# A change to a kernel

A Trainium2 kernel in raw Bass. Each change is traced through the code before it is run; then its result is given, and at the end why.

## The inputs

From the reference program:

~~~python
kernel_name = 'mk_macaron_d1_jaxref_r4_a1d12e'
_drawn_inputs = setup_inputs
def setup_inputs(seed: int=0):
    np.random.seed(seed)
    _w = jnp.asarray
    def _L0_attn_setup():
        import jax, jax.numpy as jnp
        import numpy as np
        D_MODEL = 512
        key = jax.random.key(seed)
        kx, kw, kb = jax.random.split(key, 3)
        B, T, D = (4, 1024, D_MODEL)
        x = jax.random.normal(kx, (B, T, D), dtype=jnp.float32)
        scale = 1.0 / np.sqrt(D)
        W = jax.random.uniform(kw, (D, 3 * D), dtype=jnp.float32, minval=-scale, maxval=scale)
        b = jax.random.uniform(kb, (3 * D,), dtype=jnp.float32, minval=-scale, maxval=scale)
        return {'x': x, 'W': W, 'b': b}
    _L0_attn_in = _L0_attn_setup()
    def _L0_ffn_setup():
        import jax, jax.numpy as jnp
        import numpy as np
        EPS = 1e-06
        Q_B = 128.0
        def layer_norm(x):
            mean = jnp.mean(x, axis=-1, keepdims=True)
            var = jnp.var(x, axis=-1, keepdims=True)
            return (x - mean) / jnp.sqrt(var + EPS)
        def absmax_quant(x):
            gamma = jnp.max(jnp.abs(x), axis=-1, keepdims=True)
            x_hat = jnp.clip(x * Q_B / gamma, -Q_B + EPS, Q_B - EPS)
            return x_hat * gamma / Q_B
        def ternarize_weights(w):
            gamma = jnp.mean(jnp.abs(w))
            return jnp.sign(jnp.round(w / (gamma + EPS))) * gamma
        def bitlinear(x, w):
            xn = layer_norm(x)
            x_hat = xn + jax.lax.stop_gradient(absmax_quant(xn) - xn)
            w_hat = w + jax.lax.stop_gradient(ternarize_weights(w) - w)
            return jnp.einsum('bsd,od->bso', x_hat, w_hat)
        key = jax.random.key(seed)
        k1, k2, k3 = jax.random.split(key, 3)
        B, S, D = (4, 512, 512)
        x = jax.random.normal(k1, (B, S, D), dtype=jnp.float32)
        w_fc = jax.random.normal(k2, (4 * D, D), dtype=jnp.float32) / np.sqrt(D)
        w_proj = jax.random.normal(k3, (D, 4 * D), dtype=jnp.float32) / np.sqrt(4 * D)
        return {'x': x, 'w_fc': w_fc, 'w_proj': w_proj}
    _L0_ffn_in = _L0_ffn_setup()
    _d = {'L0_attn_x': _L0_attn_in['x'], 'L0_attn_W': _L0_attn_in['W'], 'L0_attn_b': _L0_attn_in['b'], 'L0_ffn_w_fc': _L0_ffn_in['w_fc'], 'L0_ffn_w_proj': _L0_ffn_in['w_proj']}
    _x0 = _d['L0_attn_x']
    _d['L0_attn_x'] = jax.random.normal(jax.random.fold_in(jax.random.key(seed), 1), (2, 2048, 512), dtype=_x0.dtype)
    del _x0
    return _d
def setup_inputs(seed=0):
    import zlib
    import numpy as np
    out = dict(_drawn_inputs(seed))
    spreads = {}
    factors = {'L0_attn_b': 8.0}
    for name, (base, spread) in spreads.items():
        noise = np.random.default_rng([zlib.crc32(name.encode()), seed]).standard_normal(out[name].shape)
        drawn = base * np.exp(spread * noise) if base else spread * noise
        out[name] = jnp.asarray(drawn.astype(out[name].dtype))
    for name, factor in factors.items():
        out[name] = (out[name] * factor).astype(out[name].dtype)
    return out
~~~

## The kernel

This version passes the check below. Parts that the changes do not touch are left out, as marked.

~~~python
from contextlib import ExitStack
import concourse.bass as bass
from concourse import mybir
F32 = mybir.dt.float32
F16 = mybir.dt.float16
ALU = mybir.AluOpType
ACT = mybir.ActivationFunctionType
AX = mybir.AxisListType
P = 128
EPS_LN = 1e-5
EPS_BIT = 1e-6
# ... lines 12 to 17 stand in the diff
        return
    eng.wait_ge(sem, value)
def macaron_kernel(nc, x, WT, W, b, wfT, wpT, out):
    NB, T, D = x.shape
    F = wfT.shape[1]
    DC = D // P
    FB = F // P
    SUB = 4
    TOK = SUB * P
    NT = NB * T // TOK
    TPB = T // TOK
    RING = 4
    LAG = 4
    STEPS = FB
# ... lines 32 to 39 left out
    with ExitStack() as ctx:
        def sb(name, shape, dt=F32):
            return ctx.enter_context(nc.sbuf_tensor(name, shape, dt))
        def sem(name):
            return ctx.enter_context(nc.semaphore(name))
        X = sb("X", [P, NS, D])
        wf = sb("wf", [P, DC, F], F16)
        wp = sb("wp", [P, FB, D], F16)
        xT = sb("xT", [P, 2, DC, TOK], F16)
        qT = sb("qT", [P, 2, 2, DC, P], F16)
        G2 = sb("G2", [P, LAG, 2, TOK], F16)
        U = sb("U", [P, 2, 2, DC, D], F16)
        sq = sb("sq", [P, RING, TOK])
        Gacc = sb("Gacc", [P, DC, D])
        acc1 = sb("acc1", [P, TOK])
        acc2 = sb("acc2", [P, TOK])
        Tsum = sb("Tsum", [P, D])
        SB = sb("SB", [P, 2, D])
        Srow, Brow = SB[:, 0, :], SB[:, 1, :]
        ones32 = sb("ones32", [P, P])
        ones16 = sb("ones16", [P, P], F16)
        id32 = sb("id32", [P, P])
        id16 = sb("id16", [P, P], F16)
        scratch = sb("scratch", [P, 10240])
        def region(a, n, dt=F32):
            r = scratch[:, a:a + n]
            return r.bitcast(dt) if dt != F32 else r
        hl = region(0, 2048, F16).rearrange("p (h s d) -> p h s d", h=2, s=SUB)
# ... lines 68 to 73 stand in the diff
        more = region(8192, 1024).rearrange("p (r t) -> p r t", r=2)
        mu_sum = [sums[:, 3, :], more[:, 0, :], more[:, 1, :]]
        qT32 = qT[:].rearrange("p a h c t -> p (a h c t)").bitcast(F32)
        mu_term = [qT32[:, 0:512], qT32[:, 512:1024], region(9728, 512)]
        Wst = [region(a, 1536).rearrange("p (j d) -> p j d", j=3) for a in (2048, 0)]
        GH = region(6144, 2048, F16).rearrange("p (h c d) -> p h c d", h=2, c=DC)
        term = [region(a, 512) for a in (3584, 1536, 9216)]
        low16 = SB[:].rearrange("p j d -> p (j d)").bitcast(F16).rearrange("p (s d) -> p s d", d=D)
        wf_st = X[:, 4 * SUB:8 * SUB, :].rearrange("p (c s) d -> p c (s d)", c=DC)
        wp_st = [X[:, 2 * SUB:4 * SUB, :], region(2048, 4096).rearrange("p (c d) -> p c d", d=D)]
        WT_st = X[:, 4 * SUB:6 * SUB, :]
        ut = region(4096, 2048, F16).rearrange("p (r h d) -> p r h d", r=4, h=2)
        def small(name, *shape):
            return sb(name, [P, *shape])
        st = small("st", SUB, 6)
        stA = small("stA", SUB, 6)
        mF, msum, mdif, vsum, vdif, vtot = (small(n, SUB) for n in ("mF", "msum", "mdif", "vsum", "vdif", "vtot"))
        mA, nbF = small("mA", SUB), small("nbF", SUB)
# ... lines 92 to 105 stand in the diff
        red = small("red", 24)
        k1, q1, k2, q2, kk, qq, kv, prod, ip, scol, bsc, sc2 = (
            small(n, DC) for n in ("k1", "q1", "k2", "q2", "kk", "qq", "kv", "prod", "ip", "scol", "bsc", "sc2"))
        diag = sb("diag", [P, 2, 4, P])
        def bank(name):
            return ctx.enter_context(nc.psum_tensor(name, [P, 512], F32))
        H = [bank("H0"), bank("H1")]
        A = [bank(f"A{s}") for s in range(SUB)]
        S = [bank("S0"), bank("S1")]
        QB = S + H
        s_x = [sem(f"x_loaded{t}") for t in range(NT)]
        s_wf = [sem(f"wf_loaded{c}") for c in range(DC)]
        s_wp = [sem(f"wp_loaded{c}") for c in range(4)]
        s_WT, s_b = sem("WT_loaded"), sem("b_loaded")
        s_wst = [sem("Wchunk_loaded0"), sem("Wchunk_loaded1")]
        out_stored = sem("out_stored")
        const_ready = sem("const_ready")
        abs_dve, abs_act = sem("abs_dve"), sem("abs_act")
        total_ready = sem("total_ready")
        scal = sem("scalars_chain")
        thr_f = sem("thr_f")
        low_ready = sem("mask_ready")
        tern_f, tern_p = sem("tern_f"), sem("tern_p")
        tsum_ready, tsum_saved = sem("tsum_ready"), sem("tsum_saved")
        u_chain, u_scale, u_hi, u_lo, u_ready, u_saved = (
            sem(n) for n in ("u_chain", "u_scale", "u_hi", "u_lo", "u_transposed", "u_saved"))
        ln_stat, ln_aggr, ln_pre, ln_pow, ln_r, ln_v, ln_hi, ln_lo = (
            {k: sem(f"{n}{k}") for k in "FAQ"} for n in
            ("ln_stat", "ln_aggr", "ln_pre", "ln_pow", "ln_r", "ln_v", "ln_hi", "ln_lo"))
        ln_mean = {k: sem(f"ln_mean{k}") for k in "FA"}
        t_ready, t_saved = sem("t_ready"), sem("t_saved")
# ... lines 137 to 142 stand in the diff
        mu_saved = sem("mu_saved")
        qt_ready, qt_saved, q_ready, q_mul, q_add, q_saved = (
            sem(n) for n in ("qt_ready", "qt_saved", "q_ready", "q_mul", "q_add", "q_saved"))
        g_hi, g_lo, g_zero, gt_ready, gt_saved = (sem(n) for n in ("g_hi", "g_lo", "g_zero", "gt_ready", "gt_saved"))
        gu_ready, gu_saved, qd, red_ready, red_chain, s_pow, s_diag, s_row, s_saved = (
            sem(n) for n in ("gu_ready", "gu_saved", "quad_chain", "red_ready", "red_chain",
                             "s_pow", "s_diag", "s_row", "s_saved"))
# ... lines 150 to 156 stand in the diff
        @block.sync
        def _(sp):
            def load_x(t):
                sp.dma_start(X[:, t * SUB:(t + 1) * SUB, :],
                             x_v[:, t * SUB:(t + 1) * SUB, :]).then_inc(s_x[t], 16)
            load_x(0)
            for c in range(DC):
                sp.dma_start(wf_st[:, c, :], wf_v[:, c, :]).then_inc(s_wf[c], 16)
            for c in range(4):
                sp.dma_start(wp_st[c // 2][:, 4 * (c % 2):4 * (c % 2) + 4, :],
                             wp_v[:, 4 * c:4 * c + 4, :]).then_inc(s_wp[c], 16)
            with nc.allow_non_contiguous_dma(reason="the bias, one element per partition"):
# ... lines 169 to 171 left out
            sp.dma_start(WT_st, WT_v[:, 0:8, :]).then_inc(s_WT, 16)
# ... lines 173 to 200 left out
        def _(pool):
            nc.gpsimd.memset(half[:], -0.5).then_inc(const_ready, 1)
            nc.gpsimd.memset(ones32[:], 1.0).then_inc(const_ready, 1)
            nc.gpsimd.memset(ones16[:], 1.0).then_inc(const_ready, 1)
# ... lines 205 to 213 left out
            def tile(n, gram, nxt, with_q=False):
                for b in range(STEPS):
                    if b:
                        pool.wait_ge(gelu_done, FB * n + b + 1)
                        if b > 1:
                            pool.wait_ge(acc_one, (FB - 1) * n + b - 1)
                        nc.gpsimd.tensor_tensor(acc1[:], acc1[:] if b > 1 else gf[:, 0, :], gf[:, b % RING, :],
                                                ALU.add).then_inc(acc_one, 1)
# ... lines 222 to 225 left out
                rsqrt(pwP, veP, post_pre, post_pow, n)
            def quad(o):
                for g in range(1, DC):
                    for i in range(3):
# ... lines 230 to 232 left out
                        nc.gpsimd.tensor_tensor(mu_sum[i], mu_sum[i], mu_term[i], ALU.add).then_inc(mw_ready, 1)
# ... lines 234 to 251 left out
        def _(pe):
            def transposes(i, k, src, sm_lo, dst_bank, done, chunk=0):
                ps = dst_bank[:].bitcast(F16).rearrange("p (h c t) -> p h c t", h=2, c=DC)
                pe.wait_ge(sm_lo, SUB * k + i + 1)
                for h in range(2):
                    for c in range(DC):
                        last = nc.tensor.transpose(ps[:, h, c, :], src[:, h, i, c * P:(c + 1) * P], id16[:])
                last.then_inc(done, 1)
            def fc(n, b):
                B = FB * n + b
                wait(pe, gelu_done, B - 1)
                for c in range(DC):
                    for h in range(2):
                        last = nc.tensor.matmul(H[b % 2][:], wf[:, c, b * P:(b + 1) * P], xT[:, h, c, :],
                                                start=(c == 0 and h == 0), stop=(c == DC - 1 and h == 1))
                last.then_inc(h_ready, 1)
            def proj(n, b):
                pe.wait_ge(lo_done, FB * n + b + 1)
                if b == 0:
                    wait(pe, x_sub, SUB * n)
                for s in range(SUB):
                    for h in range(2):
                        last = nc.tensor.matmul(A[s][:], G2[:, b % LAG, h, s * P:(s + 1) * P], wp[:, b, :],
                                                start=(b == 0 and h == 0), stop=(b == FB - 1 and h == 1))
                    if b == FB - 1:
                        last.then_inc(p_sub, 1)
                if b < FB - 1:
                    last.then_inc(proj_done, 1)
            def gram(n, m):
# ... lines 281 to 287 left out
                g = S[m % 2]
                for s in range(SUB):
                    for i, (l, r) in enumerate(((0, 0), (0, 1), (1, 0))):
                        last = nc.tensor.matmul(g[:, 0:w], hlA[:, l, s, m * P:(m + 1) * P],
                                                hlA[:, r, s, m * P:D],
                                                start=(s == 0 and i == 0), stop=(s == SUB - 1 and i == 2))
                if m == DC - 1:
                    for c in range(DC):
                        for s in range(SUB):
                            for h in range(2):
                                last = nc.tensor.matmul(g[:, 256 + c:257 + c], hlA[:, h, s, c * P:(c + 1) * P],
                                                        ones16[:, 0:1], start=(s == 0 and h == 0),
                                                        stop=(s == SUB - 1 and h == 1))
                last.then_inc(gram_ready, 1)
            def q_transpose(n, s):
                m = n - (NT - 1)
                if s >= 2:
                    pe.wait_ge(q_mul, SUB * m + s - 1)
                transposes(s, m, hlQ, ln_lo["Q"], S[s % 2], qt_ready)
            def q_product(n, s):
                m = n - (NT - 1)
                pe.wait_ge(qt_saved, SUB * m + s + 1)
                for c in range(DC):
                    for i, (l, r) in enumerate(((0, 0), (0, 1), (1, 0))):
                        last = nc.tensor.matmul(S[s % 2][:], qT[:, s % 2, l, c, :], U[:, 0, r, c, :],
                                                start=(c == 0 and i == 0), stop=(c == DC - 1 and i == 2))
                last.then_inc(q_ready, 1)
            n_has_q = [False]
# ... lines 316 to 322 stand in the diff
                for b in range(LAG):
                    if b == 0:
                        pe.wait_ge(t_saved, SUB * (n + 1))
                    if hooks:
                        hooks(b)
                    fc(n, b)
                    if with_q and b in (1, 2):
                        q_product(n, b - 1)
                for b in range(LAG, STEPS):
                    if hooks:
                        hooks(b)
# ... lines 334 to 346 left out
                for i in range(SUB):
# ... lines 348 to 351 left out
                    proj(n, FB - LAG + i)
                    if nxt and i < 2:
                        if i == 0:
                            if with_gram:
                                pe.wait_ge(gram_saved, DC * n)
                            if with_q:
                                pe.wait_ge(q_mul, SUB * (n - (NT - 2)))
                            if hooks:
                                pe.wait_ge(tsum_saved, 1)
                        else:
                            pe.wait_ge(gelu_done, FB * (n + 1))
# ... lines 363 to 381 stand in the diff
                    for i in range(DC - 1):
                        for j in range(i + 1, DC):
                            last = nc.tensor.transpose(ps[:, k * P:(k + 1) * P], GH[:, h, i, j * P:(j + 1) * P],
                                                       id16[:])
                            k += 1
                    last.then_inc(gt_ready, 1)
                for g in range(DC):
                    m = DC - 1 - g
                    if g == 1:
                        pe.wait_ge(gt_saved, 2 * (o + 1))
                    for j, r in ((1, 0), (0, 1)):
# ... lines 393 to 395 left out
                        for c in reversed(range(DC)) if g else range(DC):
                            first_c = DC - 1 if g else 0
                            last_c = DC - 1 - first_c
                            for i, (l, h) in enumerate(((0, 0), (0, 1), (1, 0))):
                                last = nc.tensor.matmul(QB[r][:], GH[:, l, c, m * P:(m + 1) * P], U[:, j, h, c, :],
                                                        start=(c == first_c and i == 0),
                                                        stop=(c == last_c and i == 2))
                        last.then_inc(gu_ready, 1)
                for r in (3, 4, 5, 0, 1, 2):
                    if r == 3:
                        pe.wait_ge(gu_saved, 2 * (DC * o + 2) + 2)
                        pe.wait_ge(mw_ready, 3 * (DC - 1) * (o + 1))
                    if r == 0:
                        pe.wait_ge(qd, QN * (o + 1))
                    a = sums[:, r, :] if r < 4 else more[:, r - 4, :]
                    for c in range(DC):
                        last = nc.tensor.matmul(H[0][:, DC * r + c:DC * r + c + 1], a[:, c * P:(c + 1) * P],
                                                ones32[:, 0:1], start=True, stop=True)
                last.then_inc(red_ready, 1)
# ... lines 415 to 421 stand in the diff
                        last = nc.tensor.matmul(S[j][:, c * P:(c + 1) * P], ones32[:], diag[:, j, c, :],
                                                start=True, stop=True)
                    last.then_inc(s_row, 1)
                pe.wait_ge(s_saved, 2 * (o + 1))
            pe.wait_ge(const_ready, 7)
            for i in range(SUB):
                transposes(i, 0, hl, ln_lo["F"], QB[i], t_ready)
            pe.wait_ge(abs_dve, 3)
            pe.wait_ge(abs_act, 2)
            nc.tensor.matmul(A[1][:, 0:5], ones32[:], absum[:, 0, :], start=True, stop=True
                             ).then_inc(total_ready, 1)
            def first(b):
                if b < 2 or b % 4 == 0:
                    pe.wait_ge(tern_f, b // 4 + 2 if b else 1)
                if b == 3:
                    pe.wait_ge(abs_act, 5)
                    pe.wait_ge(abs_dve, 4)
                    nc.tensor.matmul(A[0][:, 0:4], ones32[:], absum[:, 1, 0:4], start=True, stop=True
                                     ).then_inc(total_ready, 1)
                if b == 4:
                    pe.wait_ge(scal, 7)
                if b == 14:
                    pe.wait_ge(tern_p, 4)
                    for c in range(FB):
                        last = nc.tensor.matmul(S[1][:], ones16[:], wp[:, c, :], start=(c == 0),
# ... lines 447 to 461 stand in the diff
                                last = nc.tensor.transpose(ps[:, h, c, :], ut[:, i % 4, h, c * P:(c + 1) * P],
                                                           id16[:])
                        last.then_inc(u_ready, 1)
            tile(0, False, False, True, first)
            tile(1, True, False, True, second)
            with pe.Fori(2, TPB + 1) as n:
                tile(n, True, False, True)
            quad(0, TPB)
            with pe.Fori(TPB + 1, NT - 1) as n:
                tile(n, True, False, True)
            rows(0, NT - 2)
# ... lines 473 to 482 left out
        def _(act):
# ... lines 484 to 493 left out
            def ln_rows(kind, k, t, dst, half):
                buf = ub if kind == "Q" else vb
                for s in (2 * half, 2 * half + 1):
# ... lines 497 to 500 left out
                    nc.scalar.activation(buf[:, s % 2, :], X[:, SUB * t + s, :], ACT.Identity, bias=nb, scale=r
                                         ).then_inc(ln_v[kind], 1)
                for s in (2 * half, 2 * half + 1):
                    act.wait_ge(ln_v[kind], SUB * k + s + 1)
                    nc.scalar.activation(dst[:, 0, s, :], buf[:, s % 2, :], ACT.Copy).then_inc(ln_hi[kind], 1)
            def save_transposed(i, k, dst, ready, done):
                act.wait_ge(ready, SUB * k + i + 1)
                nc.scalar.activation(dst, QB[i][:].bitcast(F16).rearrange("p (h c t) -> p h c t", h=2, c=DC),
                                     ACT.Copy).then_inc(done, 1)
            def save_q(m, s):
# ... lines 511 to 513 left out
                nc.scalar.activation(qT[:, s % 2], S[s % 2][:].bitcast(F16).rearrange(
                    "p (h c t) -> p h c t", h=2, c=DC), ACT.Copy).then_inc(qt_saved, 1)
            def gelu(n, b):
                B = FB * n + b
                act.wait_ge(h_ready, B + 1)
                wait(act, acc_done, B - RING + 1)
                wait(act, acc_one, (FB - 1) * n + (max(b - RING, 1) if b >= RING else b - RING + 1))
                nc.scalar.activation(gf[:, b % RING, :], H[b % 2][:], ACT.Gelu, scale=hscale[:, 0:1]
                                     ).then_inc(gelu_done, 1)
            def split(n, b, rows):
                B = FB * n + b
                act.wait_ge(gelu_done, B + 1)
                if b >= LAG:
                    act.wait_ge(proj_done, (FB - 1) * n + b - LAG + 1)
                else:
                    wait(act, p_sub, SUB * n)
                nc.scalar.activation(G2[:, b % LAG, 0, :], gf[:, b % RING, :], ACT.Copy, scale=kap[:, 0:1]
                                     ).then_inc(hi_done, 1)
                wait(act, acc_done, B - RING + 1)
# ... lines 533 to 535 left out
                nc.scalar.activation(sq[:, b % RING, :], gf[:, b % RING, :], ACT.Square).then_inc(sq_done, 1)
            def tile(n, with_gram, with_q, nxt, hooks=None, next_q=True):
                m = n - (NT - 1)
                t = n + 1 - NT if with_q else n + 1
                for b in range(STEPS + 1):
# ... lines 541 to 547 left out
                        rows = ["Q", m + 1, m + 1, hlQ, (b - 10) // 2, (q_saved, SUB * (m + 1))]
                    if with_gram and b in (4, 6):
                        rows = ["A", n - 1, n - 1, hlA, (b - 4) // 2, (ln_lo["F"], SUB * (n + 1))]
                    if nxt and b in (11, 13):
                        rows = ["F", n + 1, t, hl, (b - 11) // 2,
                                (ln_lo["A"], SUB * n) if with_gram else (ln_lo["F"], SUB * (n + 1))]
                    if b:
                        split(n, b - 1, rows)
                    if rows:
                        ln_rows(*rows[:-1])
                    if hooks:
                        hooks(b)
# ... lines 560 to 565 stand in the diff
                            act.wait_ge(h_ready, FB * (n + 1))
                        save_transposed(i, n + 1, xT[:, :, :, i * P:(i + 1) * P], t_ready, t_saved)
            act.wait_ge(const_ready, 1)
            nc.scalar.activation(warm[:], half[:, 0:1], ACT.Gelu)
            dump = qT[:].rearrange("p a h c t -> p (a h c t)")
            sums_done = [0]
            def abs_sum(src, dst, view=dump):
                wait(act, abs_act, sums_done[0])
                nc.scalar.activation(view, src, ACT.Abs, accum_out=dst).then_inc(abs_act, 1)
                sums_done[0] += 1
            def abs_sum_p(c):
                act.wait_ge(s_wp[c], 16)
# ... lines 578 to 584 left out
            ln_wait("F", 0, 1)
            ln_rows("F", 0, 0, hl, 1)
            act.wait_ge(s_wf[3], 16)
            abs_sum(wf_st[:, 3, F // 2:F], absum[:, 0, 4:5], dump[:, 0:F // 2])
            for i in range(SUB):
                save_transposed(i, 0, xT[:, :, :, i * P:(i + 1) * P], t_ready, t_saved)
            abs_sum_p(0)
            abs_sum_p(1)
            act.wait_ge(scal, 5)
            def first(b):
                if b == 1:
                    abs_sum_p(2)
# ... lines 597 to 618 stand in the diff
            tile(1, True, False, True, second)
            for t in range(3, NT):
                act.wait_ge(s_x[t], 16)
            with act.Fori(2, TPB + 1) as n:
                tile(n, True, False, True)
            def quad(o):
                act.wait_ge(gt_ready, 2 * o + 1)
                k = 0
                for i in range(DC - 1):
                    w = DC - 1 - i
                    last = nc.scalar.activation(
                        GH[:, 0, i + 1:DC, i * P:(i + 1) * P],
                        S[0][:].bitcast(F16)[:, k * P:(k + w) * P].rearrange("p (c d) -> p c d", c=w), ACT.Copy)
                    k += w
                last.then_inc(gt_saved, 1)
                for g in range(DC):
# ... lines 635 to 639 left out
                    for i, j in enumerate((1, 2, 0)):
                        if g > 1:
                            act.wait_ge(mw_ready, 3 * ((DC - 1) * o + g - 2) + i + 1)
                        nc.scalar.activation((mu_sum if g == 0 else mu_term)[i], Wst[g % 2][:, j, :], ACT.Copy,
                                             scale=mu[:, m:m + 1]).then_inc(mw_prod, 1)
# ... lines 645 to 660 left out
        def _(dve):
# ... lines 662 to 664 left out
            def ln_var(kind, k, t):
# ... lines 666 to 668 left out
                V.tensor_tensor(msum[:], stats[:, :, 1], stats[:, :, 4], ALU.add).then_inc(ln_aggr[kind], 1)
                V.tensor_tensor(mdif[:], stats[:, :, 1], stats[:, :, 4], ALU.subtract).then_inc(ln_aggr[kind], 1)
                V.tensor_tensor(vsum[:], stats[:, :, 2], stats[:, :, 5], ALU.add).then_inc(ln_aggr[kind], 1)
# ... lines 672 to 677 left out
                V.tensor_tensor(vtot[:], vsum[:], vdif[:], ALU.add).then_inc(ln_aggr[kind], 1)
                dve.wait_ge(ln_aggr[kind], A0 + 5)
                if kind == "A":
                    V.tensor_scalar(veA[:], vtot[:], 1.0 / D, EPS_LN, ALU.mult, ALU.add).then_inc(ln_pre["A"], 1)
                else:
                    V.tensor_scalar(ve[:], vtot[:], (1.0 + EPS_BIT) / D, EPS_LN * EPS_BIT, ALU.mult, ALU.add
                                    ).then_inc(ln_pre["F"], 1)
                    V.reciprocal(rz[:], vtot[:]).then_inc(ln_r["F"], 1)
# ... lines 686 to 695 left out
                    V.tensor_tensor(zz[:], rz[:], vtot[:], ALU.mult).then_inc(ln_r["F"], 1)
                    dve.wait_ge(ln_r["F"], 4 * k + 2)
                    dve.wait_ge(ln_pow["F"], k + 1)
                    V.scalar_tensor_tensor(rf[:], pw[:], XS, zz[:], ALU.mult, ALU.mult).then_inc(ln_r["F"], 1)
                    dve.wait_ge(ln_r["F"], 4 * k + 3)
                    dve.wait_ge(ln_mean["F"], k + 1)
                    V.scalar_tensor_tensor(nbF[:], mF[:], -1.0, rf[:], ALU.mult, ALU.mult).then_inc(ln_r["F"], 1)
            def ln_low(kind, k, s, dst):
# ... lines 704 to 706 left out
                V.tensor_tensor(dst[:, 1, s, :], buf[:, s % 2, :], dst[:, 0, s, :], ALU.subtract
                                ).then_inc(ln_lo[kind], 1)
            def ln_lows(kind, k, half, dst):
                ln_low(kind, k, 2 * half, dst)
                ln_low(kind, k, 2 * half + 1, dst)
            def hidden(n, b):
                B = FB * n + b
                dve.wait_ge(hi_done, B + 1)
                V.scalar_tensor_tensor(G2[:, b % LAG, 1, :], gf[:, b % RING, :], kap[:, 0:1], G2[:, b % LAG, 0, :],
                                       ALU.mult, ALU.subtract).then_inc(lo_done, 1)
                dve.wait_ge(sq_done, B + 1)
                if b == 0:
                    V.tensor_copy(acc2[:], sq[:, 0, :]).then_inc(acc_done, 1)
                else:
# ... lines 721 to 749 stand in the diff
                    row = SUB * t + s
                    V.scalar_tensor_tensor(X[:, row, :], Tsum[:], nmc[:, s:s + 1], X[:, row, :],
                                           ALU.mult, ALU.add).then_inc(x_pre, 1)
                post_product(n, t, 0)
            def post_product(n, t, pair):
                for s in (2 * pair, 2 * pair + 1):
                    row = SUB * t + s
                    dve.wait_ge(x_pre, SUB * n + s + 1)
                    dve.wait_ge(p_sub, SUB * n + s + 1)
                    V.scalar_tensor_tensor(X[:, row, :], A[s][:], cP[:, s:s + 1], X[:, row, :],
                                           ALU.mult, ALU.add).then_inc(x_sub, 1)
            def gram_add(n, m):
                dve.wait_ge(gram_ready, DC * (n - 1) + m + 1)
                w = D - m * P
                if m == DC - 1:
                    V.scalar_tensor_tensor(mu[:], S[m % 2][:, 256:256 + DC], TS / XS, mu[:],
                                           ALU.mult, ALU.add).then_inc(mu_saved, 1)
                V.scalar_tensor_tensor(Gacc[:, m, m * P:D], S[m % 2][:, 0:w], GS / XS / XS, Gacc[:, m, m * P:D],
                                       ALU.mult, ALU.add).then_inc(gram_saved, 1)
            def q_add_rows(n, s):
# ... lines 770 to 775 left out
                V.tensor_tensor(ub[:, s % 2, :], S[s % 2][:], Srow, ALU.mult).then_inc(q_mul, 1)
                V.tensor_tensor(X[:, row, :], X[:, row, :], Brow, ALU.add).then_inc(q_add, 1)
                dve.wait_ge(q_mul, k + 1)
                dve.wait_ge(q_add, k + 1)
                V.tensor_tensor(X[:, row, :], X[:, row, :], ub[:, s % 2, :], ALU.add).then_inc(q_saved, 1)
            def tile(n, with_gram, with_q, nxt, hooks=None, next_q=True, post=True):
# ... lines 782 to 786 left out
                for b in range(STEPS):
# ... lines 788 to 798 left out
                    if with_q:
                        if next_q and b in (10, 12):
                            ln_lows("Q", m + 1, (b - 10) // 2, hlQ)
                        if b in (2, 3, 7, 8):
                            q_add_rows(n, (2, 3, 7, 8).index(b))
# ... lines 804 to 825 left out
            def ternary(j, src, dst, low, done):
# ... lines 827 to 830 left out
                V.scalar_tensor_tensor(dst, src, theta[:, j, 0:1], low, ALU.is_gt, ALU.subtract
# ... lines 832 to 838 left out
            def abs_sum(c, a, w, k):
                dve.wait_ge(s_wf[c], 16)
                V.tensor_reduce(absum[:, 0, k:k + 1], wf_st[:, c, a:a + w], AX.X, ALU.add,
# ... lines 842 to 852 left out
            ln_lows("F", 0, 1, hl)
            abs_sum(3, 0, F // 2, 3)
            dve.wait_ge(total_ready, 1)
            V.tensor_reduce(gam[:, 0:1], A[1][:, 0:5], AX.X, ALU.add).then_inc(scal, 1)
            dve.wait_ge(scal, 1)
            V.tensor_scalar(gam[:, 0:1], gam[:, 0:1], 1.0 / (D * F), None, ALU.mult).then_inc(scal, 1)
            dve.wait_ge(scal, 2)
            V.tensor_scalar(theta[:, 0, 0:1], gam[:, 0:1], EPS_BIT, 0.5, ALU.add, ALU.mult).then_inc(thr_f, 1)
            V.tensor_scalar(theta[:, 0, 1:2], gam[:, 0:1], EPS_BIT, -0.5, ALU.add, ALU.mult).then_inc(thr_f, 1)
            V.tensor_scalar(hscale[:], gam[:, 0:1], 1.0 / XS, None, ALU.mult).then_inc(scal, 1)
            V.tensor_scalar(kinv[:], gam[:, 0:1], 1.0 / 64, None, ALU.mult).then_inc(scal, 1)
# ... lines 864 to 869 stand in the diff
            ternary_f(4 * P, 4 * P)
            def first(b):
                if b == 0:
                    dve.wait_ge(s_wp[3], 16)
                    V.tensor_reduce(absum[:, 1, 3:4], wp_st[1][:, 4:8, :], AX.XY, ALU.add,
                                    apply_absolute_value=True).then_inc(abs_dve, 1)
                if b == 1:
                    dve.wait_ge(total_ready, 2)
                    V.tensor_reduce(gam[:, 1:2], A[0][:, 0:4], AX.X, ALU.add).then_inc(scal, 1)
                    dve.wait_ge(scal, 7)
                    V.tensor_scalar(gam[:, 1:2], gam[:, 1:2], 1.0 / (D * F), None, ALU.mult).then_inc(scal, 1)
                    dve.wait_ge(scal, 8)
                    V.tensor_scalar(theta[:, 1, 0:1], gam[:, 1:2], EPS_BIT, 0.5, ALU.add, ALU.mult
                                    ).then_inc(thr_p, 1)
                    V.tensor_scalar(theta[:, 1, 1:2], gam[:, 1:2], EPS_BIT, -0.5, ALU.add, ALU.mult
                                    ).then_inc(thr_p, 1)
                    V.tensor_tensor(cs[:], cs[:], gam[:, 1:2], ALU.mult).then_inc(thr_p, 1)
                    dve.wait_ge(thr_p, 3)
                if b in (1, 3, 7, 9):
                    ternary_p((1, 3, 7, 9).index(b))
# ... lines 890 to 893 left out
                if b == 14:
                    dve.wait_ge(tsum_ready, 1)
                    V.tensor_copy(Tsum[:], S[1][:]).then_inc(tsum_saved, 1)
                if b in (12, 14):
                    dve.wait_ge(s_WT, 16)
                    r = slice(0, 4) if b == 12 else slice(4, 8)
                    V.tensor_reduce(acol[:, r], WT_st[:, r, :], AX.X, ALU.max, apply_absolute_value=True
                                    ).then_inc(u_chain, 1)
            def second(b):
                if b == 0:
                    dve.wait_ge(s_b, 16)
                    V.tensor_reduce(babs[:], bcol[:, 0:8].rearrange("p (c a) -> p c a", a=1), AX.X, ALU.max,
                                    apply_absolute_value=True).then_inc(u_chain, 1)
                    dve.wait_ge(u_chain, 3)
                    V.tensor_tensor(acol[:], acol[:], babs[:], ALU.max).then_inc(u_chain, 1)
                    dve.wait_ge(u_chain, 4)
                    V.reciprocal(ra[:], acol[:]).then_inc(u_chain, 1)
# ... lines 911 to 918 stand in the diff
                                               ut[:, i % 4, 0, :], ALU.mult, ALU.subtract).then_inc(u_lo, 1)
                if b == 6:
                    dve.wait_ge(s_x[2], 16)
            tile(0, False, False, True, first, post=False)
            dve.wait_ge(g_zero, 2)
            dve.wait_ge(tsum_saved, 1)
            tile(1, True, False, True, second)
            for t in range(3, NT):
                dve.wait_ge(s_x[t], 16)
            with dve.Fori(2, TPB + 1) as n:
                tile(n, True, False, True)
            def quad(o, n):
# ... lines 931 to 933 left out
                for m in range(DC):
                    dve.wait_ge(g_hi, DC * o + m + 1)
                    V.tensor_tensor(GH[:, 1, m, m * P:D], Gacc[:, m, m * P:D], GH[:, 0, m, m * P:D],
                                    ALU.subtract).then_inc(g_lo, 1)
                dve.wait_ge(gt_ready, 2 * (o + 1))
                k = 0
                for i in range(DC - 1):
                    w = DC - 1 - i
                    last = V.tensor_copy(GH[:, 1, i + 1:DC, i * P:(i + 1) * P],
                                         S[1][:].bitcast(F16)[:, k * P:(k + w) * P].rearrange("p (c d) -> p c d", c=w))
                    k += w
                last.then_inc(gt_saved, 1)
                post_rows(n, n % NT)
                post_product(n, n % NT, 1)
                for g in range(DC):
# ... lines 949 to 958 left out
                    else:
# ... lines 960 to 963 left out
                        V.tensor_tensor(sums[:, 0, :], sums[:, 0, :], term[0], ALU.add).then_inc(qd, 1)
# ... lines 965 to 967 left out
                        V.tensor_tensor(sums[:, 1, :], sums[:, 1, :], term[1], ALU.add).then_inc(qd, 1)
                        dve.wait_ge(gu_saved, 2 * (DC * o + g) + 2)
                        V.tensor_tensor(sums[:, 2, :], sums[:, 2, :], term[2], ALU.add).then_inc(qd, 1)
# ... lines 971 to 976 left out
            def quad_scale(o):
# ... lines 978 to 992 left out
                chain(V.scalar_tensor_tensor(k1[:], n_k, float(T * TS), mk, ALU.mult, ALU.add))
                chain(V.tensor_tensor(mq, mq, r_q, ALU.mult))
                chain(V.scalar_tensor_tensor(q1[:], n_q, float(T * TS), mq, ALU.mult, ALU.add))
                chain(V.tensor_tensor(kk[:], bk, mk, ALU.mult))
                chain(V.tensor_tensor(kk[:], kk[:], kk_, ALU.add))
                chain(V.tensor_tensor(qq[:], bq, mq, ALU.mult))
                chain(V.tensor_tensor(qq[:], qq[:], qq_, ALU.add))
                chain(V.tensor_tensor(k2[:], bk, k1[:], ALU.mult))
                chain(V.tensor_tensor(kk[:], kk[:], k2[:], ALU.add))
                chain(V.tensor_tensor(q2[:], bq, q1[:], ALU.mult))
                chain(V.tensor_tensor(qq[:], qq[:], q2[:], ALU.add))
# ... lines 1004 to 1007 left out
                chain_v(V.tensor_tensor(kv[:], kv[:], kv_, ALU.add))
                chain_v(V.tensor_tensor(k2[:], n_k, mv, ALU.mult))
                chain_v(V.tensor_tensor(kv[:], kv[:], k2[:], ALU.add))
# ... lines 1011 to 1015 left out
                for j, col in ((0, scol), (1, bsc)):
                    for c in range(DC):
                        last = V.tensor_scalar(diag[:, j, c, :], id32[:], col[:, c:c + 1], None, ALU.mult)
                    last.then_inc(s_diag, 1)
            def quad_rows(o):
                for j, row in ((0, Srow), (1, Brow)):
                    dve.wait_ge(s_row, 2 * o + j + 1)
                    V.tensor_copy(row, S[j][:]).then_inc(s_saved, 1)
# ... lines 1024 to 1062 left out
~~~

## The check

Each version is built for the chip and then run in the instruction-level simulator with its race detector on. The run must end, and the outputs must be finite and agree with the reference within bounds. A version can fail by a data race, a semaphore race, a deadlock, NaN or inf, wrong values, a read of memory that it has not written, or a refusal by the build. The simulator fills memory that was never written with NaN and refuses most reads of bytes that still belong to an earlier tile. The race detector takes semaphore waits and drains, with what follows from them, as order. Queue order serves between TensorE's matmuls and transposes, except in the row-tile case below; on another engine it does not order a compute instruction's write after an earlier compute instruction's read, whatever the distance. It also counts as data races, when nothing orders them, two engines on one PSUM bank and 32-partition quadrant, reads included; two matmuls from different row tiles of one tiling mode into one bank and quadrant; and two Pool instructions in which different Q7 cores both read or both write the same 16 partitions, the cores being counted from each operand's start partition. A wait on an engine's compute instruction covers its earlier compute instructions. Most reads of SBUF or PSUM bytes last written under another tensor's name are refused, padding included.

## Change 1, to the kernel above

~~~diff
--- before.py
+++ after.py
@@ -12,6 +12,8 @@
 XS = 2048.0
 US = 1024.0
 GS = 2.0 ** -5
+AS1 = 2.0 ** -4
+AS2 = 2.0 ** -19
 TS = GS * US
 def wait(eng, sem, value):
     if isinstance(value, int) and value <= 0:
@@ -68,6 +70,7 @@
         hlA = region(2048, 2048, F16).rearrange("p (h s d) -> p h s d", h=2, s=SUB)
         hlQ = region(4096, 2048, F16).rearrange("p (h s d) -> p h s d", h=2, s=SUB)
         gf = region(6144, 2048).rearrange("p (r t) -> p r t", r=4)
+        accp = region(6144, 1024, F16).rearrange("p (a h t) -> p a h t", a=2, h=2)
         vb = region(8192, 1024).rearrange("p (r t) -> p r t", r=2)
         ub = region(9216, 1024).rearrange("p (r t) -> p r t", r=2)
         sums = G2[:].rearrange("p a h t -> p (a h t)").bitcast(F32).rearrange("p (r t) -> p r t", r=4)
@@ -92,14 +95,15 @@
         ve, pw, rz, zz, rf = (small(n, SUB) for n in ("ve", "pw", "rz", "zz", "rf"))
         veA, pwA = small("veA", SUB), small("pwA", SUB)
         rA, nbA = small("rA", NS), small("nbA", NS)
-        negm, negmk, nmc, m2, var, varc, veP, pwP, rzP, zP, cP = (
-            small(n, SUB) for n in ("negm", "negmk", "nmc", "m2", "var", "varc", "veP", "pwP", "rzP", "zP", "cP"))
+        negmk, nmc, m2, var, varc, veP, pwP, rzP, zP, cP = (
+            small(n, SUB) for n in ("negmk", "nmc", "m2", "var", "varc", "veP", "pwP", "rzP", "zP", "cP"))
         half = small("half", SUB)
         absum = small("absum", 2, 5)
         warm = small("warm", 1)
         gam = small("gam", 2)
         theta = small("theta", 2, 2)
-        hscale, kap, cs, kinv = (small(n, 1) for n in ("hscale", "kap", "cs", "kinv"))
+        hscale, kap, cs, kinv, kacc1, kacc2, ksq = (
+            small(n, 1) for n in ("hscale", "kap", "cs", "kinv", "kacc1", "kacc2", "ksq"))
         mu = small("mu", DC)
         bcol = small("bcol", 12)
         acol, babs, ra, bn, raS = (small(n, 8) for n in ("acol", "babs", "ra", "bn", "raS"))
@@ -137,6 +141,7 @@
         h_ready, gelu_done, sq_done, hi_done, lo_done, acc_done, acc_one, proj_done = (
             sem(n) for n in ("h_ready", "gelu_done", "sq_done", "hi_done", "lo_done", "acc_done",
                              "acc_one", "proj_done"))
+        acc_hi, acc_lo, k_ready = sem("acc_hi"), sem("acc_lo"), sem("k_ready")
         stat_ready, post_step, post_pre, post_pow, p_sub, x_pre, x_sub = (
             sem(n) for n in ("stat_ready", "post_step", "post_pre", "post_pow", "p_sub", "x_pre", "x_sub"))
         gram_ready, gram_saved = sem("gram_ready"), sem("gram_saved")
@@ -150,7 +155,7 @@
         mw_prod, mw_ready = sem("mu_W_product"), sem("mu_W_sum")
         qt, red_saved = sem("quad_term"), sem("red_saved")
         thr_p, sc_chain, sc_one = sem("thr_p"), sem("sc_chain"), sem("sc_one")
-        POST = 9
+        POST = 8
         QN = 1 + 3 * (DC - 1)
         RC = 15
         block = ctx.enter_context(nc.Block())
@@ -316,7 +321,7 @@
             def tile(n, with_gram, with_q, nxt, hooks=None):
                 n_has_q[0] = with_q
                 if with_q:
-                    pe.wait_ge(post_step, POST * (n - 1) + 4)
+                    pe.wait_ge(post_step, POST * (n - 1) + 3)
                     q_transpose(n, 0)
                     pe.wait_ge(t_saved, SUB * n + 2)
                     q_transpose(n, 1)
@@ -363,19 +368,20 @@
                         for j in (2 * i, 2 * i + 1):
                             transposes(j, n + 1, hl, ln_lo["F"], QB[j], t_ready)
             def stats(n, nxt):
-                pe.wait_ge(acc_done, FB * (n + 1))
-                pe.wait_ge(acc_one, (FB - 1) * (n + 1))
+                pe.wait_ge(acc_lo, 2 * (n + 1))
                 if nxt:
                     pe.wait_ge(t_saved, SUB * (n + 1) + 1)
-                for j, a in enumerate((acc1, acc2)):
+                for j in range(2):
                     for s in range(SUB):
-                        last = nc.tensor.matmul(S[0][:, SUB * j + s:SUB * j + s + 1], a[:, s * P:(s + 1) * P],
-                                                ones32[:, 0:1], start=True, stop=True)
+                        for h in range(2):
+                            last = nc.tensor.matmul(S[0][:, SUB * j + s:SUB * j + s + 1],
+                                                    accp[:, j, h, s * P:(s + 1) * P], ones16[:, 0:1],
+                                                    start=(h == 0), stop=(h == 1))
                 last.then_inc(stat_ready, 1)
             def quad(o, n):
                 pe.wait_ge(g_lo, DC * (o + 1))
                 pe.wait_ge(t_saved, SUB * (n + 2))
-                pe.wait_ge(post_step, POST * n + 4)
+                pe.wait_ge(post_step, POST * n + 3)
                 for h in range(2):
                     ps = S[h][:].bitcast(F16)
                     k = 0
@@ -415,7 +421,7 @@
                 pe.wait_ge(red_saved, o + 1)
             def rows(o, n):
                 pe.wait_ge(t_saved, SUB * (n + 2))
-                pe.wait_ge(post_step, POST * n + 4)
+                pe.wait_ge(post_step, POST * n + 3)
                 for j in range(2):
                     pe.wait_ge(s_diag, 2 * o + j + 1)
                     for c in range(DC):
@@ -447,15 +453,15 @@
                                                 stop=(c == FB - 1))
                     last.then_inc(tsum_ready, 1)
             def second(b):
-                if b in (6, 8, 9, 10):
-                    k = 2 * (6, 8, 9, 10).index(b)
+                if b in (6, 7, 9, 10):
+                    k = 2 * (6, 7, 9, 10).index(b)
                     for i in (k, k + 1):
                         pe.wait_ge(u_lo, i + 1)
                         if i >= 2:
                             pe.wait_ge(u_saved, i - 1)
                         else:
                             pe.wait_ge(t_saved, 2 * SUB)
-                            pe.wait_ge(post_step, 4)
+                            pe.wait_ge(post_step, 3)
                         ps = S[i % 2][:].bitcast(F16).rearrange("p (h c t) -> p h c t", h=2, c=DC)
                         for h in range(2):
                             for c in range(DC):
@@ -560,6 +566,10 @@
                     if with_q:
                         if b in (6, 7):
                             save_q(m, b - 4)
+                act.wait_ge(acc_one, (FB - 1) * (n + 1))
+                nc.scalar.activation(accp[:, 0, 0, :], acc1[:], ACT.Copy, scale=kacc1[:, 0:1]).then_inc(acc_hi, 1)
+                act.wait_ge(acc_done, FB * (n + 1))
+                nc.scalar.activation(accp[:, 1, 0, :], acc2[:], ACT.Copy, scale=kacc2[:, 0:1]).then_inc(acc_hi, 1)
                 if nxt:
                     for i in range(SUB):
                         if i == 0:
@@ -597,22 +607,23 @@
                 if b == 10:
                     act.wait_ge(s_x[1], 16)
             def second(b):
-                if b in (5, 7, 8, 9):
-                    k = 2 * (5, 7, 8, 9).index(b)
+                if b in (2, 3, 7, 8):
+                    if b == 2:
+                        act.wait_ge(u_scale, 1)
+                    k = 2 * (2, 3, 7, 8).index(b)
+                    for i in (k, k + 1):
+                        if b >= 7:
+                            act.wait_ge(u_ready, i - 3)
+                        nc.scalar.activation(ut[:, i % 4, 0, :], WT_st[:, i, :], ACT.Copy, scale=raS[:, i:i + 1]
+                                             ).then_inc(u_hi, 1)
+                if b in (5, 6, 8, 9):
+                    k = 2 * (5, 6, 8, 9).index(b)
                     for i in (k, k + 1):
                         j, cc = i // 4, i % 4
                         act.wait_ge(u_ready, i + 1)
                         nc.scalar.activation(U[:, j, :, :, cc * P:(cc + 1) * P],
                                              S[i % 2][:].bitcast(F16).rearrange("p (h c t) -> p h c t", h=2, c=DC),
                                              ACT.Copy).then_inc(u_saved, 1)
-                if b in (2, 4, 6, 8):
-                    if b == 2:
-                        act.wait_ge(u_scale, 1)
-                    for i in (b - 2, b - 1):
-                        if b >= 6:
-                            act.wait_ge(u_ready, i - 3)
-                        nc.scalar.activation(ut[:, i % 4, 0, :], WT_st[:, i, :], ACT.Copy, scale=raS[:, i:i + 1]
-                                             ).then_inc(u_hi, 1)
                 if b == 10:
                     act.wait_ge(s_x[2], 16)
             tile(0, False, False, True, first)
@@ -721,29 +732,31 @@
                     dve.wait_ge(acc_done, B)
                     V.tensor_tensor(acc2[:], acc2[:], sq[:, b % RING, :], ALU.add).then_inc(acc_done, 1)
             def post_scalars(n):
+                for j, (a, k) in enumerate(((acc1, kacc1), (acc2, kacc2))):
+                    dve.wait_ge(acc_hi, 2 * n + j + 1)
+                    V.scalar_tensor_tensor(accp[:, j, 1, :], a[:], k[:, 0:1], accp[:, j, 0, :],
+                                           ALU.mult, ALU.subtract).then_inc(acc_lo, 1)
                 P0 = POST * n
                 dve.wait_ge(stat_ready, n + 1)
-                V.tensor_scalar(negm[:], S[0][:, 0:SUB], -1.0 / F, None, ALU.mult).then_inc(post_step, 1)
-                V.tensor_scalar(negmk[:], S[0][:, 0:SUB], -1.0 / F, kap[:, 0:1], ALU.mult, ALU.mult
-                                ).then_inc(post_step, 1)
+                V.tensor_scalar(negmk[:], S[0][:, 0:SUB], -1.0 / (AS1 * F), None, ALU.mult).then_inc(post_step, 1)
                 dve.wait_ge(post_step, P0 + 1)
-                V.tensor_tensor(m2[:], negm[:], negm[:], ALU.mult).then_inc(post_step, 1)
+                V.tensor_tensor(m2[:], negmk[:], negmk[:], ALU.mult).then_inc(post_step, 1)
+                dve.wait_ge(post_step, P0 + 2)
+                V.scalar_tensor_tensor(var[:], S[0][:, SUB:2 * SUB], 1.0 / (AS2 * F), m2[:], ALU.mult, ALU.subtract
+                                       ).then_inc(post_step, 1)
                 dve.wait_ge(post_step, P0 + 3)
-                V.scalar_tensor_tensor(var[:], S[0][:, SUB:2 * SUB], 1.0 / F, m2[:], ALU.mult, ALU.subtract
-                                       ).then_inc(post_step, 1)
+                V.tensor_scalar(varc[:], var[:], 0.0, None, ALU.max).then_inc(post_step, 1)
                 dve.wait_ge(post_step, P0 + 4)
-                V.tensor_scalar(veP[:], var[:], 0.0, EPS_BIT, ALU.max, ALU.add).then_inc(post_pre, 1)
-                V.tensor_scalar(varc[:], var[:], 0.0, None, ALU.max).then_inc(post_step, 1)
+                V.tensor_scalar(veP[:], varc[:], ksq[:, 0:1], EPS_BIT, ALU.mult, ALU.add).then_inc(post_pre, 1)
+                V.reciprocal(rzP[:], varc[:]).then_inc(post_step, 1)
                 dve.wait_ge(post_step, P0 + 5)
-                V.reciprocal(rzP[:], varc[:]).then_inc(post_step, 1)
-                dve.wait_ge(post_step, P0 + 6)
                 V.tensor_tensor(zP[:], rzP[:], varc[:], ALU.mult).then_inc(post_step, 1)
             def post_rows(n, t):
-                dve.wait_ge(post_step, POST * n + 7)
+                dve.wait_ge(post_step, POST * n + 6)
                 dve.wait_ge(post_pow, n + 1)
                 V.scalar_tensor_tensor(cP[:], pwP[:], cs[:, 0:1], zP[:], ALU.mult, ALU.mult
                                        ).then_inc(post_step, 1)
-                dve.wait_ge(post_step, POST * n + 8)
+                dve.wait_ge(post_step, POST * n + 7)
                 V.tensor_tensor(nmc[:], negmk[:], cP[:], ALU.mult).then_inc(post_step, 1)
                 dve.wait_ge(post_step, POST * (n + 1))
                 for s in range(SUB):
@@ -864,6 +877,11 @@
             dve.wait_ge(scal, 4)
             V.reciprocal(kap[:], kinv[:]).then_inc(scal, 1)
             V.tensor_scalar(cs[:], gam[:, 0:1], 0.5 / 64, None, ALU.mult).then_inc(scal, 1)
+            V.tensor_tensor(ksq[:], kinv[:], kinv[:], ALU.mult).then_inc(k_ready, 1)
+            dve.wait_ge(scal, 5)
+            V.tensor_scalar(kacc1[:], kap[:], AS1, None, ALU.mult).then_inc(k_ready, 1)
+            V.scalar_tensor_tensor(kacc2[:], kap[:], AS2, kap[:], ALU.mult, ALU.mult).then_inc(k_ready, 1)
+            dve.wait_ge(k_ready, 3)
             dve.wait_ge(thr_f, 2)
             ternary_f(0, P)
             ternary_f(P, 3 * P)
@@ -911,8 +929,8 @@
                     dve.wait_ge(u_chain, 5)
                     V.tensor_scalar(raS[:], ra[:], US, None, ALU.mult).then_inc(u_scale, 1)
                     V.tensor_tensor(bn[:], bcol[:, 0:8], ra[:], ALU.mult).then_inc(u_chain, 1)
-                if b in (3, 5, 7, 8):
-                    k = 2 * (3, 5, 7, 8).index(b)
+                if b in (3, 4, 7, 8):
+                    k = 2 * (3, 4, 7, 8).index(b)
                     for i in (k, k + 1):
                         dve.wait_ge(u_hi, i + 1)
                         V.scalar_tensor_tensor(ut[:, i % 4, 1, :], WT_st[:, i, :], raS[:, i:i + 1],
~~~

### Trace

1. Hunks in order.
- AS1 = 2^-4 and AS2 = 2^-19 are added.
- `accp = region(6144, 1024, F16)` is a view [2, 2, 512] on scratch, at the same start as `gf`.
- `negm` goes; `kacc1`, `kacc2`, `ksq` come, one column each.
- Semaphores `acc_hi`, `acc_lo`, `k_ready` are added. POST goes 9 to 8.
- PE waits on `post_step` go from +4 to +3 (q tile, quad, rows, second).
- `stats` waits `acc_lo` and multiplies fp16 `accp` halves by `ones16` into S[0] columns 0 to 7.
- PE `second` steps are (6, 7, 9, 10).
- ACT gains two Copies at tile end, into `accp[:, 0, 0]` and `accp[:, 1, 0]`.
- ACT `second` has new steps, hi at 2, 3, 7, 8 and saves at 5, 6, 8, 9.
- DVE `post_scalars` gains the low halves and rescaled statistics; `post_rows` thresholds move.
- DVE setup computes `ksq`, `kacc1`, `kacc2`.
- DVE `second` low halves go to (3, 4, 7, 8).

2. POST count. In `post_scalars` the increments are negmk 1, m2 2, var 3, varc 4, rzP 5, zP 6; `post_rows` adds cP 7, nmc 8. That is 8. `post_rows` waits +6 before reading zP and +7 before reading cP. The +3 on PE names var, the last reader of S[0]; negmk is earlier on DVE and is covered. Consistent.

3. Scale and range. `kacc1 = kap*AS1`, so S[0][:, 0:4] holds AS1*kap*sum, and division by AS1*F gives minus the mean times kap, the old `negmk`. `kacc2 = kap*AS2*kap`, and var is then kap^2 times the true variance; `ksq = kinv^2` undoes that in `veP`. zP stays about 1. With F = 2048 and gam near 0.035, kap is about 1800. A sum of sixteen gelus times 112 stays in the hundreds to low thousands, and the squares times about 6 stay small, so fp16 holds both. hi plus lo keeps about 22 bits. Values agree.

4. Scalar columns. `kacc1` waits `scal` 5, which follows both `kap` and the `cs` write. ACT waits only `scal` 5, not `k_ready`. Is `kacc1` ordered before the ACT read? DVE does `dve.wait_ge(k_ready, 3)` before its later work, and ACT in split waits `acc_done, B - RING + 1`, positive from B = 4 on. That DVE increment comes after the wait on `k_ready`, so the columns are ordered.

5. acc1 and acc2 reuse. Pool's next-tile write of `acc1` comes after `rsqrt(pwP, veP, post_pre, ...)`, whose `post_pre` increment follows `stat_ready`, hence `acc_lo` and `acc_hi`. (The body of rsqrt is left out; the call carries the semaphore.) DVE's next `tensor_copy(acc2)` follows its own wait on `stat_ready`, which PE raises after `acc_lo`. Both readers of each buffer are behind these waits.

6. accp against `gelu(n+1, 0)`. gf row r is words 6144+512r on, so `accp[:, 0]` is gf row 0 and `accp[:, 1]` is gf row 1. The next gelu waits `h_ready` of fc(n+1, 0). PE's stats of tile n precede that fc, since tile n+1 with q opens on `post_step` of tile n, and PE matmuls complete in order per the Trainium skill's TensorE page. That direction is ordered.

7. The other direction: who still reads gf row 0 when ACT writes `accp[:, 0, 0, :]`? With FB = 16 and RING = 4, row 0 last holds b = 12, row 1 holds b = 13. Readers of row 0 at b = 12:
- Pool: `tensor_tensor(acc1, ..., gf[:, 0])`.
- ACT: Copy with `kap` and Square in split(n, 12).
- DVE: `V.scalar_tensor_tensor(G2[:, b % LAG, 1, :], gf[:, b % RING, :], ...)` in hidden(n, 12), followed by `lo_done` 16n+13 and `acc_done` 16n+13.

The write waits `act.wait_ge(acc_one, (FB - 1) * (n + 1))`. For n = 0 that is 15, all of Pool's adds. Pool's last add waited `gelu_done` 16, and gelu(15) is queued on ACT after split(13), so the wait covers ACT's own reads of row 0 too. Pool and ACT are ordered.

8. DVE's read. What does ACT know of DVE by then? For n = 0:
- gelu(15): `acc_done` >= 15 - 4 + 1 = 12, so hidden 0 to 11.
- split(15): again `acc_done` >= 12; `proj_done` >= 15 - 4 + 1 = 12, meaning proj(0, 11), which waited `lo_done` 12, so again hidden 11.
- h_ready 16 from fc(15) waits `gelu_done` 14 only; proj(12) stands after the main loop, as `proj(n, FB - LAG + i)`.
- Pool's adds wait `gelu_done` and `acc_one`, neither of them DVE's.

These reach at most hidden(11), one short of hidden(12). The old rule for overwriting row 0 was gelu at B = 16, waiting `acc_done` 13. The new wait `act.wait_ge(acc_done, FB * (n + 1))`, which would cover it, stands after the first Copy.

9. Could an unseen line cover it? The lines inside split (533 to 535) and inside ln_rows (497 to 500) are left out. The printed rows thresholds name earlier phases: `ln_lo["A"], SUB * n`, `ln_lo["F"], SUB * (n + 1)` or `q_saved, SUB * (m + 1)`, and rows are set at 4, 6, 10, 11, 12, 13, not for split(15) at step 16. A tile with `nxt` false has no F rows after step 12. No printed wait puts hidden(12) before the Copy. The bytes overlap: the Copy writes words 6144 to 6399, the DVE read covers 6144 to 6655.

10. Row 1. The second Copy comes after `acc_done` 16(n+1), past every hidden, and after the `acc_one` wait. DVE's low write to `accp[:, 1, 1]` waits `acc_hi`, behind that. Only the first Copy is exposed.

11. Deadlock at tile end. ACT's `acc_done` 16 needs split(15), already issued. DVE's `acc_hi` needs ACT and, through `acc_one`, Pool. PE's stats wait `acc_lo` and `t_saved` 4(n+1)+1; ACT's first save needs transposes issued before stats. No cycle.

12. `second`. PE 6 needs u_lo 2 (DVE 3, from ACT 2). ACT 5 saves after gelu(5), so PE gets to step 6; PE 7 needs u_saved 2 and u_lo 4 (DVE 4). ACT 7's hi Copies need u_ready 2 and ACT 8's need 4, both past; ACT 8's saves need u_ready 6, from PE 9. PE 9 needs u_lo 6 from DVE 7, PE 10 u_lo 8 from DVE 8. The chain advances. Gram's place in the loop is left out, so S sharing there stays undecided.

13. Weighing. Arithmetic, counts and progress hold. The forecast is a data race: ACT's Copy into `accp[:, 0, 0, :]` against DVE's read of gf row 0 in hidden(n, 12), first at the end of tile 0. Timing may often finish the read first, but the detector goes by waits and drains, not by timing, so it should be reported whatever the schedule. The remaining doubt is the left-out lines.

Verdict before the run: it fails with a data race (chance of passing: 14 in 100).

### Result

The version failed with a data race.

~~~text
RaceCondition: Single-core race (core 0)
WRITE(scratch) without proper synchronization with prior op READ(scratch) which is DVE instruction #101, but this WRITE is only synchronized with DVE instructions through #100.
Prior Instruction I-8136 : DVE TensorScalarPtr wait:S[hi_done]>=13 out=[dt.float16@G2_set+512:[[4096, 128], [1, 512]]] in=[dt.float32@scratch_set+6144:[[10240, 128], [1, 512]], dt.float32@kap_set:[[1, 128], [1, 1]], dt.float16@G2_set:[[4096, 128], [1, 512]]] op0=AluOpType.mult reverse0=False op1=AluOpType.subtract reverse1=False apply_transpose=False is_tensor_scalar_addr=False is_scalar_tensor_tensor=True is_tensor_tensor_scan=False negate_second_output=False  update:S[lo_done]++1
Current Instruction I-5297 : ACT Activation wait:S[acc_one]>=15 out=[dt.float16@scratch_set+12288:[[20480, 128], [1, 512]]] in=[dt.float32@acc1_set:[[512, 128], [1, 512]], 0, dt.float32@kacc1_set:[[1, 128], [1, 1]], 0] func=ActivationFunctionType.Copy  update:S[acc_hi]++1
~~~

## Trying a fix

Step 8 found this fault. DVE #101, waiting hi_done >= 13, is the low-half product of hidden(0, 12) reading scratch+6144, row 0 of gf. The ACT Copy waits only acc_one >= 15 and writes fp16 scratch+12288, the same byte. ACT knows DVE through #100; acc_done must precede this Copy.

~~~diff
--- before.py
+++ after.py
@@ -568,6 +568,6 @@
                             save_q(m, b - 4)
                 act.wait_ge(acc_one, (FB - 1) * (n + 1))
+                act.wait_ge(acc_done, FB * (n + 1))
                 nc.scalar.activation(accp[:, 0, 0, :], acc1[:], ACT.Copy, scale=kacc1[:, 0:1]).then_inc(acc_hi, 1)
-                act.wait_ge(acc_done, FB * (n + 1))
                 nc.scalar.activation(accp[:, 1, 0, :], acc2[:], ACT.Copy, scale=kacc2[:, 0:1]).then_inc(acc_hi, 1)
                 if nxt:
~~~

At tile end acc_done >= FB * (n + 1) follows every hidden of the tile, so it covers DVE's reads of both gf rows, in every tile. No count changes. The wait already stood before the second Copy, and nothing that it needs waits for the first one, so no cycle arises. The remaining risk is a second fault: the order of stats against writes of GH on the same words, or the S banks shared by the moved steps of second with gram, in left-out lines. Chance of passing: 77 in 100.

The patched version passed the check.

The run confirms that `acc_done` >= `FB * (n + 1)` ahead of the first Copy clears the race in the simulator; the patched version was not run on a chip. It cures the fault, with more order than needed. By the printed lines 16n+13 would cover the reader in `hidden(n, 12)`. Waiting for 16n+16 gives up the first Copy's overlap with `hidden` 13 to 15. The second Copy already had this wait, and no printed line shows another place to mend.

## Why change 1 failed

The deciding rule is the one on the architecture page of the Trainium skill: engines run independently and only semaphores order them. Before the change the next writer of gf row 0 was `gelu` at B = 16, which waits `acc_done` 13, and that increment comes later on DVE than the read. On a chip, a lagging DVE would read fp16 sums as gelu values (not run).

The trace in hindsight. Step 8 decided it, with step 7 naming the reader, and step 9's byte overlap is right as well. One side claim is false: step 4 says that `scal` 5 follows the `cs` write, but `kap` raises `scal` to 5 and `cs` raises it to 6. `kacc1` reads only `kap`, so that step's conclusion stands.

Step 6 rests on the left-out call of `stats`, and its `post_step` reason covers only tiles with q. Step 9 left open lines 533 to 535 and 497 to 500; the message settles that nothing there covers the read. The patched version only moves one wait ahead of the first Copy, so step 10's finding that just that Copy is exposed holds in the simulator, as do step 11's progress and the S sharing that step 12 left undecided.

To carry over. When a new write reuses a ring slot ahead of the ring's own next writer, list every engine that reads the slot's last trip and count, per engine, how far the writer's waits reach. A wait placed after the write, or one that stops a trip short, does not cover it.
